# A change to a kernel

A Trainium2 kernel in raw Bass. Each change is traced through the code before it is run; then its result is given, and at the end why.

## The inputs

From the reference program:

~~~python
kernel_name = 'mk_flamingo_gated_d2_seqx_r8_c36bc8'
~~~

The reference program's inputs, by name, type and shape:

~~~text
x: float32 [8, 56, 128]
ctx_1024: float32 [8, 1500, 128]
g_xattn: float32 [2]
g_ffn: float32 [2]
L0_xattn_Wq: float32 [128, 128]
L0_xattn_bq: float32 [128]
L0_xattn_Wk: float32 [128, 128]
L0_xattn_bk: float32 [128]
L0_xattn_Wv: float32 [128, 128]
L0_xattn_bv: float32 [128]
L0_xattn_Wo: float32 [128, 128]
L0_xattn_bo: float32 [128]
L0_ffn_Wr: float32 [128, 8]
L0_ffn_W1: float32 [8, 128, 512]
L0_ffn_b1: float32 [8, 512]
L0_ffn_W2: float32 [8, 512, 128]
L0_ffn_b2: float32 [8, 128]
L1_xattn_Wk: float32 [128, 128]
L1_xattn_Wv: float32 [128, 128]
L1_xattn_bv: float32 [128]
L1_xattn_Wq: float32 [128, 128]
L1_xattn_bq: float32 [128]
L1_xattn_Wo: float32 [128, 128]
L1_xattn_bo: float32 [128]
L1_ffn_w1: float32 [512, 128]
L1_ffn_conv_w: float32 [512, 1, 3]
L1_ffn_conv_b: float32 [512]
L1_ffn_w2: float32 [128, 512]
~~~

## The kernel

This version passes the check below. Parts that the changes do not touch are left out, as marked.

~~~python
import concourse.bass as bass
from concourse import mybir
from contextlib import ExitStack
NB, SQ, D = 8, 56, 128
SK = 1500
NTOK = NB * SQ
H, DH = 16, 8
KT, NT = 125, 12
CH, NCH = 500, 3
TPC = NT // NCH
HQ = H * SQ
QG, GC = 4, 224
# ... lines 13 to 16 left out
TT, NTT = 112, 4
E, F, FC = 8, 512, 4
SP1 = SQ + 2
MAGIC = 12582912.0
# ... lines 21 to 33 left out
def flamingo_kernel(nc, x_d, ctx_d, early_d, late_d, w1_d, w2_d, out_d):
    fp32, f32r, bf16 = mybir.dt.float32, mybir.dt.float32r, mybir.dt.bfloat16
    ALU, ACT, AX = mybir.AluOpType, mybir.ActivationFunctionType, mybir.AxisListType
    with ExitStack() as ctx:
        def sb(name, shape, dt=fp32):
            return ctx.enter_context(nc.sbuf_tensor(name, shape, dt))
        sems = {}
        def sem(name):
            if name not in sems:
                sems[name] = ctx.enter_context(nc.semaphore(name))
            return sems[name]
# ... lines 45 to 49 left out
        def la(name):
            a, n = LATE[name]
            return late[:, a:a + n]
# ... lines 53 to 61 stand in the diff
        q_hi = sb("q_hi", [128, NTOK], f32r)
        q_lo = sb("q_lo", [128, NTOK], f32r)
        qd_hi = sb("qd_hi", [128, 2, HQ], f32r)
        qd_lo = sb("qd_lo", [128, 2, HQ], f32r)
        q_st = sb("q_st", [128, 2, HQ], f32r)
        rowmax = sb("rowmax", [128, RT * NCH])
        negmax = sb("negmax", [128, RT])
        negrow = sb("negrow", [RT, 128], f32r)
        o_all = sb("o_all", [128, NB, OC])
        recip = sb("recip", [128, OC])
        o_cur = sb("o_cur", [128, 2, OC])
        w1_sb = sb("w1_sb", [128, E * F])
        x_tok = sb("x_tok", [TT, NTT, D])
        xn = sb("xn", [TT, NTT, D])
        x_T = sb("x_T", [128, NTOK])
        stats = sb("stats", [TT, NTT, 6])
        meanvar = sb("meanvar", [TT, NTT, 2])
        rstd = sb("rstd", [TT, NTT])
        minus_half = sb("minus_half", [TT, NTT])
        tgate = sb("tgate", [128, 4])
        c0 = sb("c0", [128, 1])
        ones = sb("ones", [128, 128])
# ... lines 84 to 94 stand in the diff
               o_all[:, :, :].rearrange("p b c -> p (b c)")[:, 0:FC * NTOK]]
# ... lines 96 to 108 stand in the diff
        SBANK, OBANK, MBANK = 4, 6, 7
        bank_bf = [b.bitcast(bf16) for b in bank]
        xq_view = ctx_nat[0:TT, 0, 0:NTT * D // 2].bitcast(bf16).rearrange("p (k d) -> p k d", k=NTT)
# ... lines 112 to 117 stand in the diff
        w1_v = w1_d.rearrange("e d f -> d e f")
        w2_v = w2_d.rearrange("e (c p) d -> p e c d", p=128)
        PIECES = [("T", 0), ("K", 0), ("V", 0), ("T", 1), ("K", 1), ("V", 1), ("T", 2), ("K", 2), ("V", 2)]
        PER_T = [2, 2, 3, 2, 2, 3, 2, 2, 3]
        FIRST = [sum(PER_T[:t]) for t in range(len(PER_T))]
        SROWS = RT * NCH
# ... lines 124 to 128 left out
        def steps(eng, body, queries=lambda: None):
# ... lines 130 to 133 left out
            body(0, 1, True, True, True)
            with eng.Fori(1, NB // 2 - 1) as r:
                body(r, 0, True, True, True)
# ... lines 137 to 142 stand in the diff
            eng.wait_ge(s, n)
        block = ctx.enter_context(nc.Block())
        @block.sync
        def _(sp):
            sp.dma_start(x_tok[:, :, :], x_v).then_inc(sem("x_loaded"), 16)
            sp.dma_start(early[:, :], early_d).then_inc(sem("early_loaded"), 16)
            for n in range(2):
                sp.dma_start(ctx_nat[0:KT, n, :], ctx_v[n, :, :]).then_inc(sem(f"ctx_loaded{n}"), 16)
            sp.wait_ge(sem("ones"), 1)
            n = 2 * QG * SK // KT
            sp.dma_start(k_st[96:97, :, :, :].bitcast(fp32).rearrange("p a g (t k) -> p (a g t) k", k=KT), ones[0:n, 0:KT])\
                .then_inc(sem("k_ones"), 16)
            def body(r, par, attn, rows, keys):
# ... lines 156 to 159 left out
                if rows:
                    wait(sp, sem("st_done"), NT * b)
                    sp.wait_ge(sem("k_lo_done"), NCH * (b + 2))
# ... lines 163 to 166 left out
                if rows:
                    sp.wait_ge(sem("qd_done"), b + 2)
                    for g in range(QG):
                        for blk, part in enumerate((qd_hi, qd_lo, qd_hi)):
                            if load and (g, blk) == (QG - 1, 2):
                                sp.wait_ge(sem("t_done"), NCH * (b + 3))
                            sp.dma_start(q_st[32 * blk:32 * blk + 32, o, GC * g:GC * g + GC].bitcast(fp32),
                                         part[32 * g:32 * g + 32, o, GC * g:GC * g + GC].bitcast(fp32))\
                                .then_inc(sem(f"q_stacked{o}"), 16)
                if load:
                    if not rows:
                        sp.wait_ge(sem("t_done"), NCH * (b + 3))
                    sp.dma_start(ctx_nat[0:KT, par, :], ctx_v[n, :, :]).then_inc(sem(f"ctx_loaded{par}"), 16)
                if rows:
                    sp.wait_ge(sem("negrow_done"), b + 2)
                    sp.dma_start(q_st[96:97, o, :].bitcast(fp32).rearrange("a (m c) -> a m c", m=RT),
                                 negrow[:, :].bitcast(fp32)).then_inc(sem(f"q_stacked{o}"), 16)
# ... lines 184 to 196 stand in the diff
        @block.tensor
        def _(pe):
            mm, tp = nc.tensor.matmul, nc.tensor.transpose
            def transpose_x(name):
                pe.wait_ge(sem(f"{name}_xn"), 1)
                for k in range(NTT):
                    last = tp(bank[MBANK][:, TT * k:TT * k + TT], xn[:, k, :], ident[0:TT, 0:TT])
                last.then_inc(sem(f"{name}_xnT"), 1)
            def back_to_tokens(name, src):
                pe.wait_ge(sem(f"{name}_y"), 1)
                for k in range(NTT):
                    last = tp(bank[MBANK][0:TT, D * k:D * k + D], src[:, TT * k:TT * k + TT], ident)
                last.then_inc(sem(f"{name}_yT"), 1)
            pe.wait_ge(sem("early_loaded"), 16)
            def queries():
                transpose_x("ln0")
                pe.wait_ge(sem("ln0_xT"), 1)
                mm(bank[OBANK][:, 0:NTOK], ea("wq"), x_T[:, :], start=True, stop=True).then_inc(sem("q_mm"), 1)
            def piece(b, r, par, kind, j, rows, keys):
# ... lines 216 to 219 left out
                if kind == "T" and keys:
# ... lines 221 to 224 left out
                    if not early_step:
                        wait(pe, sem("v_done"), NCH * (b + 1) + j)
# ... lines 227 to 232 left out
                if kind == "K" and keys:
                    pe.wait_ge(sem("ctx_T_done"), NCH * n + j + 1)
                    if early_step and (b, j) == (-2, 2):
                        pe.wait_ge(sem("k_lo_done"), 1)
                    if early_step and (b, j) == (-1, 0):
                        pe.wait_ge(sem("k_lo_done"), NCH)
                    mm(m[:, 0:CH], ea("wk"), ctx_T[:, par, CH * j:CH * j + CH], start=True, stop=True)\
                        .then_inc(sem("k_mm"), 1)
                if kind == "V" and rows:
                    if keys:
                        pe.wait_ge(sem("k_lo_done"), NCH * n + j + 1)
                    else:
                        wait(pe, sem("v_done"), NCH * (b + 1) + j)
# ... lines 246 to 251 left out
            def values(b, par, t):
                pe.wait_ge(sem("exp_done"), NT * b + t + 1)
                if t == 0:
                    pe.wait_ge(sem("v_done"), NCH * (b + 1))
# ... lines 256 to 270 left out
            def body(r, par, attn, rows, keys):
# ... lines 272 to 274 left out
                for t in range(NT):
                    rows_t = iter(range(FIRST[t], FIRST[t] + PER_T[t]) if rows and t < len(PER_T) else ())
                    def row_chunk():
# ... lines 278 to 281 left out
                        if u == 0:
                            pe.wait_ge(sem("k_hi_done"), NCH * (b + 2))
# ... lines 284 to 286 left out
                        mm(bank[SBANK + u % 2][:, 0:CH], qd_hi[:, o, 128 * c:128 * c + 128],
                           k_hi[:, o, CH * m:CH * m + CH], start=True, stop=True).then_inc(sem("row_mm"), 1)
                    if attn:
                        if t == 0:
                            if isinstance(b, int) and b == 0:
                                pe.wait_ge(sem("k_ones"), 16)
                                pe.wait_ge(sem("v_done"), NCH)
                                pe.wait_ge(sem("k_lo_done"), 2 * NCH)
                            pe.wait_ge(sem(f"k_stacked{par}"), 16 * 12 * (r + 1))
                            pe.wait_ge(sem(f"q_stacked{par}"), 16 * 13 * (r + 1))
                        wait(pe, sem("exp_done"), NT * b + t - 1)
# ... lines 298 to 301 left out
                        last.then_inc(sem("st_done"), 1)
# ... lines 303 to 305 left out
                    elif later:
                        values(b - 1, o, NT - 1)
# ... lines 308 to 311 left out
                    if rows and t == 9:
                        pe.wait_ge(sem("max_done"), b + 2)
                        tp(bank[SBANK][0:RT, 0:128], negmax[:, :], ident).then_inc(sem("max_T"), 1)
                    if later and t == 10:
                        if rows:
                            pe.wait_ge(sem("v_done"), NCH * (b + 2))
                        else:
# ... lines 319 to 327 stand in the diff
            for s in range(6):
                a = VC * (s // 3) + SQ * (s % 3)
                last = mm(bank[5][:, 0:NTOK], la("woslot")[:, D * s:D * s + D], o_all[:, :, a:a + SQ],
# ... lines 331 to 336 stand in the diff
                last = mm(bank[6][0:TT, E * k:E * k + E], x_T[:, TT * k:TT * k + TT], la("wr"), start=True, stop=True)
            last.then_inc(sem("logits"), 1)
            pe.wait_ge(sem("w1_loaded"), 16)
            def up(e):
                for c in range(FC):
                    if e >= 1:
                        pe.wait_ge(sem("gelu_done"), FC * (e - 1) + c + 1)
                    mm(bank[c][:, 0:NTOK], w1_sb[:, F * e + 128 * c:F * e + 128 * c + 128], x_T[:, :],
                       start=True, stop=True).then_inc(sem("up_mm"), 1)
            def down(e):
                if e >= 2:
                    pe.wait_ge(sem("mix_done"), e - 1)
                pe.wait_ge(sem("gelu_done"), FC * (e + 1))
                h = hid[e % 2]
                for k in range(NTT):
                    for c in range(FC):
# ... lines 353 to 358 stand in the diff
                last = tp(bank[7][0:E, TT * k:TT * k + TT], rt[:, 3, k, :], ident[0:TT, 0:TT])
            last.then_inc(sem("gates_T"), 1)
            pe.wait_ge(sem("gate_T"), 1)
            for k in range(NTT):
                last = mm(bank[6][0:TT, D * k:D * k + D], gate_T[:, TT * k:TT * k + TT], la("b2")[0:E, :], start=True, stop=True)
            last.then_inc(sem("b2_mm"), 1)
            pe.wait_ge(sem("w2_loaded"), 16)
            for e in range(1, E):
# ... lines 367 to 412 stand in the diff
                    if n >= 2:
                        pe.wait_ge(sem("p_T"), n - 1)
                    for i in range(TPC):
                        t = TPC * j + i
# ... lines 417 to 432 stand in the diff
            mm(bank[1][:, 0:NTOK], la("wo1"), v1_T, start=True, stop=True).then_inc(sem("att1_mm"), 1)
            back_to_tokens("att1", y_T)
            pe.wait_ge(sem("xq_done"), 1)
            pe.wait_ge(sem("ident_bf"), 1)
            for k in range(NTT):
                last = tp(bank_bf[2][:, TT * k:TT * k + TT], xq_view[:, k, :], ident_bf[0:TT, 0:TT])
# ... lines 439 to 441 left out
            for k in range(NTT):
                last = mm(bank[3][:, TT * k:TT * k + TT], ones[0:TT, :], xn[:, k, 0:TT], start=True, stop=True)
            last.then_inc(sem("xs_mm"), 1)
            pe.wait_ge(sem("xq_T"), 1)
            pe.wait_ge(sem("fw1_q"), 1)
            for c in range(FC):
                mm(bank[4 + c][:, 0:NTOK], fw1_q[:, 128 * c:128 * c + 128], xqT_view, start=True, stop=True)\
                    .then_inc(sem("h1_mm"), 1)
            for k in range(NTT):
                if k == 0:
                    pe.wait_ge(sem("silu_done"), FC)
                    pe.wait_ge(sem("h1_read"), FC)
# ... lines 454 to 473 stand in the diff
            act.wait_ge(sem("early_loaded"), 16)
            A(tgate[:, :], ea("gates"), ACT.Tanh).then_inc(sem("tgate"), 1)
            def queries():
                act.wait_ge(sem("ln0_xnT"), 1)
                A(x_T[:, :], bank[MBANK][:, 0:NTOK], ACT.Copy).then_inc(sem("ln0_xT"), 1)
            def piece(b, r, par, kind, j, rows, keys):
# ... lines 480 to 482 left out
                if kind == "T" and keys:
                    act.wait_ge(sem("t_done"), NCH * n + j + 1)
                    A(ctx_T[:, par, CH * j:CH * j + CH], m[:, 0:CH], ACT.Copy).then_inc(sem("ctx_T_done"), 1)
                if kind == "K" and keys:
                    act.wait_ge(sem("k_mm"), NCH * n + j + 1)
# ... lines 488 to 491 left out
                    A(k_hi[:, par, CH * j:CH * j + CH], m[:, 0:CH], ACT.Identity, bias=ea("bk")).then_inc(sem("k_hi_done"), 1)
                if kind == "V" and rows:
                    act.wait_ge(sem("v_mm"), NCH * (b + 1) + j + 1)
                    if j == 0:
                        wait(act, sem("pv_done"), NT * b)
# ... lines 497 to 504 stand in the diff
            def body(r, par, attn, rows, keys):
                b = 2 * r + par
                for t in range(NT):
                    if attn:
                        act.wait_ge(sem("st_done"), NT * b + t + 1)
                        wait(act, sem("pv_done"), NT * b + t - 2 + t % 2)
                        A(probs[0:KT, t % 3, :].rearrange("p (a c) -> p a c", a=2),
                          ps_all[0:KT, 2 * (t % 2):2 * (t % 2) + 2, 0:2 * GC], ACT.Exp).then_inc(sem("exp_done"), 1)
                    if t < len(PIECES):
                        piece(b, r, par, *PIECES[t], rows, keys)
                    if rows and t == 9:
                        act.wait_ge(sem("max_T"), b + 2)
                        if not isinstance(b, int) or b >= 0:
# ... lines 518 to 528 stand in the diff
            A(rt[:, 1, :, :], rt[:, 0, :, :], ACT.Exp).then_inc(sem("exp_logits"), 1)
            act.wait_ge(sem("gates_T"), 1)
            A(gate_T[:, :], bank[7][0:E, 0:NTOK], ACT.Copy).then_inc(sem("gate_T"), 1)
            act.wait_ge(sem("norm_done"), NB)
            act.wait_ge(sem("att0_mm"), 1)
            for e in range(E):
                for c in range(FC):
                    act.wait_ge(sem("up_mm"), FC * e + c + 1)
                    if e >= 2 and c == 0:
# ... lines 538 to 543 stand in the diff
            A(qp_T, bank[6][:, 0:NTOK], ACT.Identity, bias=la("bq1")).then_inc(sem("qp_T"), 1)
            act.wait_ge(sem("qt_mm"), 1)
# ... lines 546 to 571 stand in the diff
            A(y_T[:, :], bank[1][:, 0:NTOK], ACT.Identity, bias=la("bo1")).then_inc(sem("att1_y"), 1)
            act.wait_ge(sem("xq_tp"), 1)
# ... lines 574 to 585 stand in the diff
            chain = [0]
            def link(ins):
                chain[0] += 1
                ins.then_inc(sem("dve_chain"), 1)
                dve.wait_ge(sem("dve_chain"), chain[0])
            def layernorm(name):
                for k in range(NTT):
                    last = V.bn_stats(stats[:, k, :], x_tok[:, k, :])
                link(last)
                for k in range(NTT):
                    last = V.bn_aggr(meanvar[:, k, :], stats[:, k, :])
                last.then_inc(sem(f"{name}_var"), 1)
                dve.wait_ge(sem(f"{name}_rstd"), 1)
                for k in range(NTT):
                    last = V.tensor_scalar(xn[:, k, :], x_tok[:, k, :], meanvar[:, k, 0:1], rstd[:, k:k + 1],
                                           ALU.subtract, ALU.mult)
                last.then_inc(sem(f"{name}_xn"), 1)
# ... lines 603 to 612 left out
            def queries():
# ... lines 614 to 616 left out
                V.tensor_tensor(q_lo[:, :], q_f[:, :], q_hi[:, :].bitcast(fp32), ALU.subtract).then_inc(sem("q_parts"), 1)
            def out_to_sbuf(b, par):
                dve.wait_ge(sem("pv_done"), NT * (b + 1))
                m = bank[OBANK]
                V.tensor_copy(o_cur[:, par, :], m[:, 0:OC]).then_inc(sem("o_done"), 1)
            def normalise(b, par):
                dve.wait_ge(sem("den_mm"), b + 1)
                m = bank[MBANK]
                V.reciprocal(recip[:, :], m[:, 0:OC]).then_inc(sem("recip_done"), 1)
                dve.wait_ge(sem("recip_done"), b + 1)
                V.tensor_tensor(o_all[:, b, :], o_cur[:, par, :], recip[:, :], ALU.mult).then_inc(sem("norm_done"), 1)
            def body(r, par, attn, rows, keys):
                b = 2 * r + par
                later = attn and not (isinstance(b, int) and b == 0)
                for t in range(NT):
# ... lines 632 to 638 left out
                    if t < len(PIECES):
                        kind, j = PIECES[t]
                        if kind == "K" and keys:
                            dve.wait_ge(sem("k_hi_done"), NCH * (b + 2) + j + 1)
# ... lines 643 to 645 left out
                    if rows and t == len(PER_T) - 1:
                        dve.wait_ge(sem("row_done"), SROWS * (b + 2))
                        V.tensor_reduce(negmax[:, :], rowmax[:, :].rearrange("p (c m) -> p c m", m=NCH), AX.X, ALU.max,
                                        negate=True).then_inc(sem("max_done"), 1)
# ... lines 650 to 654 left out
            def add_back(name, gate):
                dve.wait_ge(sem(f"{name}_yT"), 1)
                for k in range(NTT):
                    last = V.scalar_tensor_tensor(x_tok[:, k, :], bank[MBANK][0:TT, D * k:D * k + D], tgate[0:TT, gate:gate + 1],
                                                  x_tok[:, k, :], ALU.mult, ALU.add)
                link(last)
# ... lines 661 to 667 left out
            V.tensor_tensor(rt[:, 0, :, :], lg, bc(small[:, 0, :]), ALU.subtract).then_inc(sem("rel_logits"), 1)
            dve.wait_ge(sem("rel_logits"), 1)
            link(V.tensor_scalar(rt[:, 2, :, :], rt[:, 0, :, :], 0.0, None, ALU.is_ge))
            link(V.tensor_tensor(rt[:, 2, :, :], rt[:, 2, :, :],
                                 ea("first")[0:TT, :].unsqueeze(1).to_broadcast([TT, NTT, E]), ALU.mult))
            link(V.tensor_reduce(small[:, 1, :], rt[:, 2, :, :], AX.X, ALU.max))
            link(V.tensor_tensor(rt[:, 2, :, :], rt[:, 2, :, :], bc(small[:, 1, :]), ALU.is_equal))
            dve.wait_ge(sem("exp_logits"), 1)
            link(V.tensor_reduce(small[:, 2, :], rt[:, 1, :, :], AX.X, ALU.add))
            link(V.reciprocal(small[:, 3, :], small[:, 2, :]))
            link(V.tensor_scalar(small[:, 4, :], small[:, 3, :], tgate[0:TT, 2:3], None, ALU.mult))
            V.tensor_tensor(rt[:, 3, :, :], rt[:, 2, :, :], bc(small[:, 4, :]), ALU.mult).then_inc(sem("gates"), 1)
            dve.wait_ge(sem("b2_mm"), 1)
# ... lines 681 to 725 stand in the diff
            link(V.reciprocal(small[:, 6, :], small[:, 5, :]))
            link(V.tensor_scalar(small[:, 6, :], small[:, 6, :], 127.0, None, ALU.mult))
            for k in range(NTT):
                last = V.tensor_scalar(xn[:, k, :], xn[:, k, :], small[:, 6, k:k + 1], MAGIC, ALU.mult, ALU.add)
            link(last)
            xn_flat = xn[:, :, :].rearrange("p k d -> p (k d)")
            link(V.tensor_scalar(xn_flat, xn_flat, MAGIC, 127.0, ALU.subtract, ALU.min))
            V.tensor_scalar(xq_view.rearrange("p k d -> p (k d)"), xn_flat, -128.0, None, ALU.max).then_inc(sem("xq_done"), 1)
            dve.wait_ge(sem("xq_done"), 1)
            link(V.tensor_scalar(small[:, 7, :], small[:, 5, :], wsc[0:TT, 4:5], 1.0 / 127.0, ALU.mult, ALU.mult))
# ... lines 736 to 771 stand in the diff
            G = nc.gpsimd
            G.memset(minus_half[:, :], -0.5).then_inc(sem("minus_half"), 1)
            pool.wait_ge(sem("minus_half"), 1)
            def rsqrt(name):
                pool.wait_ge(sem(f"{name}_var"), 1)
                G.tensor_scalar(rstd[:, :], meanvar[:, :, 1], 1e-5, None, ALU.add).then_inc(sem(f"{name}_eps"), 1)
# ... lines 778 to 783 stand in the diff
            pool.wait_ge(sem("q_parts"), 1)
            pool.dma_start(late[:, :], late_d).then_inc(sem("late_loaded"), 16)
            pool.dma_start(w1_sb[:, :].rearrange("p (e f) -> p e f", e=E), w1_v).then_inc(sem("w1_loaded"), 16)
            def body(r, par, attn, rows, keys):
                b = 2 * r + par
                o = 1 - par
                if keys:
# ... lines 791 to 793 left out
                    for k, (dst, src) in enumerate(((qd_hi, q_hi), (qd_lo, q_lo))):
                        s = src[:, :].bitcast(fp32).rearrange("p (b q) -> p b q", b=NB)[:, b + 2, :]
                        last = G.tensor_tensor(dst[:, par, :].rearrange("p (h q) -> p h q", h=H),
                                               s.unsqueeze(1).to_broadcast([128, H, SQ]), mask, ALU.mult)
# ... lines 798 to 810 stand in the diff
    from concourse.bass_utils import run_bass_kernel_spmd as run
    a = {k: np.asarray(v) for k, v in inputs.items()}
    f4 = np.float32
    def pack(table, n, parts):
        out = np.zeros((128, n), f4)
        for name, arr in parts.items():
            at, w = table[name]
            out[:arr.shape[0], at:at + w] = arr
# ... lines 819 to 830 left out
        for row in ([32 * g + DH * i] if g < 4 else [32 * (g - 4) + DH * i, 32 * (g - 2) + DH * i]):
# ... lines 832 to 857 left out
~~~

## The check

Each version is built for the chip and then run in the instruction-level simulator with its race detector on. The run must end, and the outputs must be finite and agree with the reference within bounds. A version can fail by a data race, a semaphore race, a deadlock, NaN or inf, wrong values, a read of memory that it has not written, or a refusal by the build. The simulator fills memory that was never written with NaN and refuses most reads of bytes that still belong to an earlier tile.

## Change 1, to the kernel above

~~~diff
--- before.py
+++ after.py
@@ -53,9 +53,6 @@
         ident = ea("ident")
         ctx_nat = sb("ctx_nat", [128, 2, NT * D])
         ctx_T = sb("ctx_T", [128, 2, SK])
-        k_hi = sb("k_hi", [128, 2, SK], f32r)
-        k_lo = sb("k_lo", [128, 2, SK], f32r)
-        k_st = sb("k_st", [128, 2, QG, SK], f32r)
         v_aug = sb("v_aug", [128, 2, NT, VG, 32])
         probs = sb("probs", [128, 3, HQ])
         q_f = sb("q_f", [128, NTOK])
@@ -84,11 +81,19 @@
         small = sb("small", [TT, 8, NTT])
         rt = sb("rt", [TT, 4, NTT, E])
         gate_T = sb("gate_T", [E, NTOK])
-        den1 = sb("den1", [128, 3])
+        den1 = sb("den1", [128, 2, 3])
+        magic = sb("magic", [128, 1])
         wsc = sb("wsc", [128, 8])
         ident_bf = sb("ident_bf", [128, 128], bf16)
         fw1_q = sb("fw1_q", [128, F], bf16)
         fw2_q = sb("fw2_q", [128, F], bf16)
+        with ExitStack() as layer0:
+            sb0 = lambda name, shape: layer0.enter_context(nc.sbuf_tensor(name, shape, f32r))
+            k_hi = sb0("k_hi", [128, 2, SK])
+            k_lo = sb0("k_lo", [128, 2, SK])
+            k_st = sb0("k_st", [128, 2, QG, SK])
+        ctxT_late = sb("ctxT_late", [128, 2, 2, SK])
+        ctx_late = sb("ctx_late", [128, NB // 2 - 1, 2, NT * D])
         y_T = q_f
         w2_sb = v_aug[:, :, :, :, :].rearrange("p a t g c -> p (a t g c)")[:, 0:E * F]
         hid = [probs[:, 0:2, :].rearrange("p a c -> p (a c)"),
@@ -96,13 +101,14 @@
         v_flat = v_aug[:, :, :, :, :].rearrange("p a t g c -> p (a t g c)")
         p_row = v_flat[:, 0:SK]
         p_T = v_flat[:, 1536:3072]
-        ctx_pair = [ctx_nat[:, :, :], w1_sb[:, 0:2 * NT * D].rearrange("p (b c) -> p b c", b=2)]
+        ctx_pair = [ctx_nat[:, :, :]] + [ctx_late[:, i, :, :] for i in range(NB // 2 - 1)]
+        ctxT_pair = [ctx_T[:, :, :], ctxT_late[:, 0, :, :], ctxT_late[:, 1, :, :], ctx_T[:, :, :]]
         qt_pad = hid[1][:, 0:NB * 64].rearrange("p (b q) -> p b q", q=64)
         qp_T = hid[0][:, 0:NTOK]
         c_nat = hid[0][:, 448:576]
         c_T = hid[0][:, 576:1024].rearrange("p (b q) -> p b q", q=SQ)
         v1_T = hid[0][:, 1024:1472]
-        hconv = v_flat[:, 0:FC * NB * SP1].rearrange("p (c b s) -> p c b s", c=FC, b=NB)
+        hconv = w1_sb[:, 0:FC * NB * SP1].rearrange("p (c b s) -> p c b s", c=FC, b=NB)
         ps = [ctx.enter_context(nc.psum_tensor(f"bank{i}", [128, 512], fp32)) for i in range(4, 8)]
         ps_all = ctx.enter_context(nc.psum_tensor("banks", [128, 4, 512], fp32))
         bank = [ps_all[:, i, :] for i in range(4)] + [p[:, :] for p in ps]
@@ -112,6 +118,7 @@
         xqT_view = ctx_nat[:, 0, 512:512 + NTOK // 2].bitcast(bf16)
         hq_view = ctx_T[0:TT, 0, 0:NTT * F // 2].bitcast(bf16)
         hqT_view = ctx_T[:, 1, 0:FC * NTOK // 2].bitcast(bf16)
+        hq_f32 = w1_sb[0:TT, FC * NB * SP1:FC * NB * SP1 + NTT * F].rearrange("p (k f) -> p k f", k=NTT)
         x_v = x_d.rearrange("(k p) d -> p k d", p=TT)
         out_v = out_d.rearrange("(k p) d -> p k d", p=TT)
         ctx_v = ctx_d.rearrange("b (p t) d -> b p (t d)", t=NT)
@@ -137,6 +144,8 @@
                 body(r, 1, True, True, True)
             body(NB // 2 - 1, 0, True, True, False)
             body(NB // 2 - 1, 1, True, False, False)
+        def piece1_bank(n):
+            return n % 4 if n < 18 else 6 + n % 2
         def wait(eng, s, n):
             if isinstance(n, int) and n <= 0:
                 return
@@ -184,13 +193,10 @@
             steps(sp, body)
             sp.wait_ge(sem("pv_done"), NT * NB)
             sp.dma_start(w2_sb.rearrange("p (e c d) -> p e c d", e=E, c=FC), w2_v).then_inc(sem("w2_loaded"), 16)
+            sp.wait_ge(sem("st_done"), NT * NB)
             for p in range(1, NB // 2):
-                if p == 1:
-                    sp.wait_ge(sem("up_mm"), FC * E)
-                if p >= 2:
-                    sp.wait_ge(sem("pv1_done"), p - 1)
                 for bb in range(2):
-                    sp.dma_start(ctx_pair[p % 2][0:KT, bb, :], ctx_v[2 * p + bb, :, :]).then_inc(sem(f"pair_loaded{p % 2}"), 16)
+                    sp.dma_start(ctx_pair[p][0:KT, bb, :], ctx_v[2 * p + bb, :, :]).then_inc(sem(f"pair_loaded{p}"), 16)
             sp.wait_ge(sem("x4_done"), NTT)
             sp.dma_start(out_v, x_tok[:, :, :]).then_inc(sem("stored"), 16)
             sp.wait_ge(sem("stored"), 16)
@@ -319,9 +325,29 @@
                             pe.wait_ge(sem("recip_done"), b - 1)
                         denominators(b - 1, o)
             steps(pe, body, queries)
+            def ctx_transposes(first, end):
+                for n in range(first, end):
+                    p, bb, j = n // 6, n % 6 // NCH, n % NCH
+                    if n % 6 == 0:
+                        if p == 0:
+                            pe.wait_ge(sem("ctx_loaded0"), 16 * (NB // 2 + 1))
+                            pe.wait_ge(sem("ctx_loaded1"), 16 * (NB // 2 + 1))
+                        else:
+                            pe.wait_ge(sem(f"pair_loaded{p}"), 32)
+                    if n == 12:
+                        pe.wait_ge(sem("gelu_done"), FC * E)
+                    if n >= 4:
+                        pe.wait_ge(sem("ctx1_T"), n - 1 if n >= 20 else n - 3)
+                    for i in range(TPC):
+                        t = TPC * j + i
+                        last = tp(bank[piece1_bank(n)][:, KT * i:KT * i + KT], ctx_pair[p][0:KT, bb, D * t:D * t + D],
+                                  ident[0:KT, 0:KT])
+                    last.then_inc(sem("t1_done"), 1)
             values(NB - 1, 1, NT - 1)
             pe.wait_ge(sem("recip_done"), NB - 1)
+            ctx_transposes(0, 2)
             denominators(NB - 1, 1)
+            ctx_transposes(2, 6)
             pe.wait_ge(sem("late_loaded"), 16)
             mm(bank[4][:, 0:1], la("wo"), ea("bv"), start=True, stop=True).then_inc(sem("c0_mm"), 1)
             pe.wait_ge(sem("norm_done"), NB)
@@ -331,6 +357,7 @@
                           start=(s == 0), stop=(s == 5))
             last.then_inc(sem("att0_mm"), 1)
             back_to_tokens("att0", y_T)
+            ctx_transposes(6, 12)
             transpose_x("ln1")
             pe.wait_ge(sem("ln1_xT"), 1)
             for k in range(NTT):
@@ -353,6 +380,7 @@
                         last = mm(bank[4 + e % 2][0:TT, D * k:D * k + D], h[:, NTOK * c + TT * k:NTOK * c + TT * k + TT],
                                   w2_sb[:, F * e + D * c:F * e + D * c + D], start=(c == 0), stop=(c == FC - 1))
                 last.then_inc(sem("down_mm"), 1)
+            pe.wait_ge(sem("ctx1_T"), 12)
             up(0)
             pe.wait_ge(sem("gates"), 1)
             for k in range(NTT):
@@ -367,46 +395,33 @@
                 up(e)
                 down(e - 1)
             down(E - 1)
+            ctx_transposes(12, 18)
             transpose_x("ln2")
             pe.wait_ge(sem("ln2_xT"), 1)
             mm(bank[6][:, 0:NTOK], la("wq1"), x_T[:, :], start=True, stop=True).then_inc(sem("qp_mm"), 1)
             pe.wait_ge(sem("qp_T"), 1)
             mm(bank[7][:, 0:NTOK], la("wk1"), qp_T, start=True, stop=True).then_inc(sem("qt_mm"), 1)
-            def pair_transposes(p):
-                for bb in range(2):
-                    for j in range(NCH):
-                        n = 6 * p + 3 * bb + j
-                        if bb == 0 and j == 0:
-                            if p == 0:
-                                pe.wait_ge(sem("ctx_loaded0"), 16 * (NB // 2 + 1))
-                                pe.wait_ge(sem("ctx_loaded1"), 16 * (NB // 2 + 1))
-                            else:
-                                pe.wait_ge(sem(f"pair_loaded{p % 2}"), 32 * ((p + 1) // 2))
-                            if p == 0:
-                                pe.wait_ge(sem("qt_pad"), 1)
-                        if n >= 2:
-                            pe.wait_ge(sem("ctx1_T"), n - 1)
-                        for i in range(TPC):
-                            t = TPC * j + i
-                            last = tp(bank[6 + n % 2][:, KT * i:KT * i + KT], ctx_pair[p % 2][0:KT, bb, D * t:D * t + D],
-                                      ident[0:KT, 0:KT])
-                        last.then_inc(sem("t1_done"), 1)
             def pair_scores(p):
                 if p >= 1:
                     pe.wait_ge(sem("exp1_done"), p)
                 else:
                     pe.wait_ge(sem("qt_pad"), 1)
+                    pe.wait_ge(sem("ctx1_T"), 18)
+                if p == 3:
+                    pe.wait_ge(sem("ctx1_T"), 24)
                 for j in range(NCH):
                     for bb in range(2):
-                        pe.wait_ge(sem("ctx1_T"), 6 * p + 3 * bb + j + 1)
-                        last = mm(bank[j][64 * bb:64 * bb + 64, 0:CH], qt_pad[:, 2 * p + bb, :], ctx_T[:, bb, CH * j:CH * j + CH],
-                                  start=True, stop=True)
+                        last = mm(bank[j][64 * bb:64 * bb + 64, 0:CH], qt_pad[:, 2 * p + bb, :],
+                                  ctxT_pair[p][:, bb, CH * j:CH * j + CH], start=True, stop=True)
                 last.then_inc(sem("s1_mm"), 1)
-            pair_transposes(0)
+            def transpose_c(p):
+                pe.wait_ge(sem("c_nat"), p + 1)
+                tp(bank[5][:, 128:256], c_nat, ident).then_inc(sem("c_tp"), 1)
+            pair_scores(0)
+            ctx_transposes(18, 24)
             for p in range(NB // 2):
-                pair_scores(p)
                 if p + 1 < NB // 2:
-                    pair_transposes(p + 1)
+                    pair_scores(p + 1)
                 pe.wait_ge(sem("exp1_done"), p + 1)
                 for j in range(NCH):
                     n = NCH * p + j
@@ -417,16 +432,15 @@
                         last = tp(bank[3 + n % 2][0:KT, 128 * i:128 * i + 128], p_row[:, KT * t:KT * t + KT], ident)
                     last.then_inc(sem("pt_done"), 1)
                 if p >= 1:
-                    pe.wait_ge(sem("c_T"), p)
+                    transpose_c(p - 1)
                 for t in range(NT):
                     if t % TPC == 0:
                         pe.wait_ge(sem("p_T"), NCH * p + t // TPC + 1)
                     for bb in range(2):
                         last = mm(bank[5][64 * bb:64 * bb + 64, 0:D], p_T[0:KT, 128 * t + 64 * bb:128 * t + 64 * bb + 64],
-                                  ctx_pair[p % 2][0:KT, bb, D * t:D * t + D], start=(t == 0), stop=(t == NT - 1))
+                                  ctx_pair[p][0:KT, bb, D * t:D * t + D], start=(t == 0), stop=(t == NT - 1))
                 last.then_inc(sem("pv1_done"), 1)
-                pe.wait_ge(sem("c_nat"), p + 1)
-                tp(bank[5][:, 0:128], c_nat, ident).then_inc(sem("c_tp"), 1)
+            transpose_c(NB // 2 - 1)
             pe.wait_ge(sem("c_T"), NB // 2)
             mm(bank[0][:, 0:NTOK], la("wv1"), c_T, start=True, stop=True).then_inc(sem("v1_mm"), 1)
             pe.wait_ge(sem("v1_T"), 1)
@@ -454,20 +468,22 @@
                 for c in range(FC):
                     last = tp(bank[4 + k][0:TT, 128 * c:128 * c + 128], hid[1][:, NTOK * c + TT * k:NTOK * c + TT * k + TT], ident)
                 last.then_inc(sem("h_tok"), 1)
-            for c in range(FC):
-                if c == 0:
-                    pe.wait_ge(sem("hq_done"), NTT)
-                for k in range(NTT):
-                    last = tp(bank_bf[c][:, TT * k:TT * k + TT], hq_view[:, F * k + 128 * c:F * k + 128 * c + 128],
+            pe.wait_ge(sem("fw2_q"), 1)
+            def hidden_transposes(k):
+                pe.wait_ge(sem("hq_done"), k + 1)
+                for c in range(FC):
+                    last = tp(bank_bf[k][:, TT * c:TT * c + TT], hq_view[:, F * k + 128 * c:F * k + 128 * c + 128],
                               ident_bf[0:TT, 0:TT])
                 last.then_inc(sem("hq_tp"), 1)
-            pe.wait_ge(sem("fw2_q"), 1)
-            pe.wait_ge(sem("hq_T"), FC)
-            for k in range(NTT):
+            hidden_transposes(0)
+            for k in range(NTT):
+                if k + 1 < NTT:
+                    hidden_transposes(k + 1)
+                pe.wait_ge(sem("hq_T"), k + 1)
                 for c in range(FC):
-                    last = mm(bank[4][0:TT, D * k:D * k + D], hqT_view[:, NTOK * c + TT * k:NTOK * c + TT * k + TT],
+                    last = mm(bank[4 + k][0:TT, 0:D], hqT_view[:, FC * TT * k + TT * c:FC * TT * k + TT * c + TT],
                               fw2_q[:, D * c:D * c + D], start=(c == 0), stop=(c == FC - 1))
-            last.then_inc(sem("y2_mm"), 1)
+                last.then_inc(sem("y2_mm"), 1)
         @block.scalar
         def _(act):
             A = nc.scalar.activation
@@ -497,8 +513,6 @@
                         if isinstance(b, int) and b == -1:
                             act.wait_ge(sem("v_const"), 1)
                     mv = m[0:KT, :].rearrange("p (t c) -> p t c", t=TPC)
-                    for i in range(0, TPC, 2):
-                        pass
                     dst = v_aug[0:KT, o, TPC * j:TPC * j + TPC, :, :]
                     A(dst[:, :, 0:5, 0:24], mv[:, :, 0:120].rearrange("p t (g c) -> p t g c", g=5), ACT.Copy)
                     A(dst[:, :, 5, 0:8], mv[:, :, 120:128], ACT.Copy).then_inc(sem("v_done"), 1)
@@ -518,11 +532,20 @@
                             act.wait_ge(sem(f"q_stacked{par}"), 16 * 13 * (r + 1))
                         A(negrow[:, :], bank[SBANK][0:RT, 0:128], ACT.Copy).then_inc(sem("negrow_done"), 1)
             steps(act, body, queries)
+            def evac_ctx(first, end):
+                for n in range(first, end):
+                    act.wait_ge(sem("t1_done"), n + 1)
+                    if n == 18:
+                        act.wait_ge(sem("s1_mm"), 1)
+                    A(ctxT_pair[n // 6][:, n % 6 // NCH, CH * (n % NCH):CH * (n % NCH) + CH],
+                      bank[piece1_bank(n)][:, 0:CH], ACT.Copy).then_inc(sem("ctx1_T"), 1)
+            evac_ctx(0, 6)
             act.wait_ge(sem("c0_mm"), 1)
             A(c0[:, :], bank[4][:, 0:1], ACT.Identity, bias=ea("bo")).then_inc(sem("c0_done"), 1)
             act.wait_ge(sem("c0_done"), 1)
             act.wait_ge(sem("att0_mm"), 1)
             A(y_T[:, :], bank[5][:, 0:NTOK], ACT.Identity, bias=c0[:, :]).then_inc(sem("att0_y"), 1)
+            evac_ctx(6, 12)
             act.wait_ge(sem("ln1_xnT"), 1)
             A(x_T[:, :], bank[MBANK][:, 0:NTOK], ACT.Copy).then_inc(sem("ln1_xT"), 1)
             act.wait_ge(sem("rel_logits"), 1)
@@ -538,6 +561,7 @@
                         act.wait_ge(sem("down_mm"), e - 1)
                     A(hid[e % 2][:, NTOK * c:NTOK * c + NTOK], bank[c][:, 0:NTOK], ACT.Gelu,
                       bias=la("b1")[:, FC * e + c:FC * e + c + 1]).then_inc(sem("gelu_done"), 1)
+            evac_ctx(12, 18)
             act.wait_ge(sem("ln2_xnT"), 1)
             A(x_T[:, :], bank[MBANK][:, 0:NTOK], ACT.Copy).then_inc(sem("ln2_xT"), 1)
             act.wait_ge(sem("qp_mm"), 1)
@@ -546,26 +570,30 @@
             act.wait_ge(sem("qt_zero"), 1)
             A(qt_pad[:, :, 0:SQ], bank[7][:, 0:NTOK].rearrange("p (b q) -> p b q", b=NB), ACT.Copy,
               scale=float(D) ** -0.5).then_inc(sem("qt_pad"), 1)
-            def evac_ctx(p):
-                for bb in range(2):
-                    for j in range(NCH):
-                        n = 6 * p + 3 * bb + j
-                        act.wait_ge(sem("t1_done"), n + 1)
-                        if p >= 1 and bb == 0 and j == 0:
-                            act.wait_ge(sem("s1_mm"), p)
-                        A(ctx_T[:, bb, CH * j:CH * j + CH], bank[6 + n % 2][:, 0:CH], ACT.Copy).then_inc(sem("ctx1_T"), 1)
-            evac_ctx(0)
-            for p in range(NB // 2):
+            def pair_exp(p):
                 act.wait_ge(sem("max1_done"), p + 1)
                 if p >= 1:
                     act.wait_ge(sem("pt_done"), NCH * p)
-                A(p_row.rearrange("p (a c) -> p a c", a=NCH), ps_all[:, 0:NCH, 0:CH], ACT.Exp, bias=den1[:, 0:1],
-                  accum_out=den1[:, 1:2]).then_inc(sem("exp1_done"), 1)
+                A(p_row.rearrange("p (a c) -> p a c", a=NCH), ps_all[:, 0:NCH, 0:CH], ACT.Exp, bias=den1[:, p % 2, 0:1],
+                  accum_out=den1[:, p % 2, 1:2]).then_inc(sem("exp1_done"), 1)
+            def evac_c(p):
+                act.wait_ge(sem("c_tp"), p + 1)
+                A(c_T[:, 2 * p:2 * p + 2, :], bank[5][:, 128:256].rearrange("p (b q) -> p b q", b=2)[:, :, 0:SQ], ACT.Copy)\
+                    .then_inc(sem("c_T"), 1)
+            pair_exp(0)
+            evac_ctx(18, 24)
+            for p in range(NB // 2):
+                for j in range(NCH):
+                    n = NCH * p + j
+                    act.wait_ge(sem("pt_done"), n + 1)
+                    if p >= 1 and j == 0:
+                        act.wait_ge(sem("pv1_done"), p)
+                    A(p_T[0:KT, 512 * j:512 * j + 512], bank[3 + n % 2][0:KT, :], ACT.Copy).then_inc(sem("p_T"), 1)
+                if p >= 1:
+                    evac_c(p - 1)
                 if p + 1 < NB // 2:
-                    evac_ctx(p + 1)
-                act.wait_ge(sem("c_tp"), p + 1)
-                A(c_T[:, 2 * p:2 * p + 2, :], bank[5][:, 0:128].rearrange("p (b q) -> p b q", b=2)[:, :, 0:SQ], ACT.Copy)\
-                    .then_inc(sem("c_T"), 1)
+                    pair_exp(p + 1)
+            evac_c(NB // 2 - 1)
             act.wait_ge(sem("v1_mm"), 1)
             A(v1_T, bank[0][:, 0:NTOK], ACT.Identity, bias=la("bv1")).then_inc(sem("v1_T"), 1)
             act.wait_ge(sem("att1_mm"), 1)
@@ -574,12 +602,23 @@
             A(xqT_view, bank_bf[2][:, 0:NTOK], ACT.Copy).then_inc(sem("xq_T"), 1)
             act.wait_ge(sem("xs_mm"), 1)
             A(x_T[:, :], bank[3][:, 0:NTOK], ACT.Copy).then_inc(sem("xs_row"), 1)
-            for c in range(FC):
+            def silu(c):
                 act.wait_ge(sem("conv_done"), c + 1)
                 A(hid[1][:, NTOK * c:NTOK * c + NTOK], hid[0][:, NTOK * c:NTOK * c + NTOK], ACT.Silu).then_inc(sem("silu_done"), 1)
             for c in range(FC):
-                act.wait_ge(sem("hq_tp"), c + 1)
-                A(hqT_view[:, NTOK * c:NTOK * c + NTOK], bank_bf[c][:, 0:NTOK], ACT.Copy).then_inc(sem("hq_T"), 1)
+                act.wait_ge(sem("h1_read"), c + 1)
+                A(hid[0][:, NTOK * c:NTOK * c + NTOK].rearrange("p (b s) -> p b s", b=NB), hconv[:, c, :, 0:SQ], ACT.Identity,
+                  scale=la("convw")[:, 3 * c:3 * c + 1], bias=la("convb")[:, c:c + 1]).then_inc(sem("tap0"), 1)
+                if c >= 1:
+                    silu(c - 1)
+            silu(FC - 1)
+            act.wait_ge(sem("h_scale"), 1)
+            act.wait_ge(sem("magic"), 1)
+            for k in range(NTT):
+                A(hq_f32[:, k, :], bank[4 + k][0:TT, :], ACT.Identity, scale=small[:, 6, k:k + 1], bias=magic[0:TT, :]).then_inc(sem("h_round"), 1)
+            for k in range(NTT):
+                act.wait_ge(sem("hq_tp"), k + 1)
+                A(hqT_view[:, FC * TT * k:FC * TT * (k + 1)], bank_bf[k][:, 0:FC * TT], ACT.Copy).then_inc(sem("hq_T"), 1)
         @block.vector
         def _(dve):
             V = nc.vector
@@ -681,45 +720,46 @@
             dve.wait_ge(sem("gates"), 1)
             x_flat = x_tok[:, :, :].rearrange("p k d -> p (k d)")
             link(V.tensor_tensor(x_flat, bank[6][0:TT, :], x_flat, ALU.add))
-            for e in range(E):
+            def mix(e):
                 dve.wait_ge(sem("down_mm"), e + 1)
                 for k in range(NTT):
                     last = V.scalar_tensor_tensor(x_tok[:, k, :], bank[4 + e % 2][0:TT, D * k:D * k + D], rt[:, 3, k, e:e + 1],
                                                   x_tok[:, k, :], ALU.mult, ALU.add)
                 last.then_inc(sem("mix_done"), 1)
                 dve.wait_ge(sem("mix_done"), e + 1)
-            layernorm("ln2")
-            V.memset(qt_pad, 0.0).then_inc(sem("qt_zero"), 1)
-            def pair_max(p):
-                dve.wait_ge(sem("s1_mm"), p + 1)
-                V.tensor_reduce(den1[:, 0:1], ps_all[:, 0:NCH, 0:CH], AX.XY, ALU.max, negate=True).then_inc(sem("max1_done"), 1)
-            for p in range(NB // 2):
-                pair_max(p)
-                for j in range(NCH):
-                    n = NCH * p + j
-                    dve.wait_ge(sem("pt_done"), n + 1)
-                    if p >= 1 and j == 0:
-                        dve.wait_ge(sem("pv1_done"), p)
-                    V.tensor_copy(p_T[0:KT, 512 * j:512 * j + 512], bank[3 + n % 2][0:KT, :]).then_inc(sem("p_T"), 1)
-                dve.wait_ge(sem("exp1_done"), p + 1)
-                link(V.reciprocal(den1[:, 2:3], den1[:, 1:2]))
-                dve.wait_ge(sem("pv1_done"), p + 1)
-                V.tensor_scalar(c_nat, bank[5][:, 0:D], den1[:, 2:3], None, ALU.mult).then_inc(sem("c_nat"), 1)
-            add_back("att1", 1)
-            layernorm("ln3")
+            def ternary(i, name, q):
+                link(V.tensor_scalar(la(name), la(name), wsc[:, 6 + i:7 + i], MAGIC, ALU.mult, ALU.add))
+                link(V.tensor_scalar(la(name), la(name), MAGIC, 1.0, ALU.subtract, ALU.min))
+                V.tensor_scalar(q[:, :], la(name), -1.0, None, ALU.max).then_inc(sem(f"{name}_q"), 1)
+            mix(0)
             for i, name in enumerate(("fw1", "fw2")):
                 V.tensor_reduce(wsc[:, i:i + 1], la(name), AX.X, ALU.add, apply_absolute_value=True)\
                     .then_inc(sem("w_abs"), 1)
+            V.tensor_copy(ident_bf[:, :], ident).then_inc(sem("ident_bf"), 1)
+            mix(1)
             dve.wait_ge(sem("w_mean"), 1)
             link(V.tensor_scalar(wsc[:, 4:6], wsc[:, 2:4], 1.0 / (D * F), 1e-5, ALU.mult, ALU.max))
             link(V.reciprocal(wsc[:, 6:8], wsc[:, 4:6]))
-            for i, (name, q) in enumerate((("fw1", fw1_q), ("fw2", fw2_q))):
-                link(V.tensor_scalar(la(name), la(name), wsc[:, 6 + i:7 + i], MAGIC, ALU.mult, ALU.add))
-                link(V.tensor_scalar(la(name), la(name), MAGIC, 1.0, ALU.subtract, ALU.min))
-                V.tensor_scalar(q[:, :], la(name), -1.0, None, ALU.max).then_inc(sem(f"{name}_q"), 1)
-            V.tensor_copy(ident_bf[:, :], ident).then_inc(sem("ident_bf"), 1)
-            def scales(src, row):
-                link(V.tensor_reduce(small[:, 5, :], src, AX.X, ALU.max, apply_absolute_value=True))
+            mix(2)
+            ternary(0, "fw1", fw1_q)
+            mix(3)
+            ternary(1, "fw2", fw2_q)
+            for e in range(4, E):
+                mix(e)
+            layernorm("ln2")
+            for p in range(NB // 2 + 1):
+                if p < NB // 2:
+                    dve.wait_ge(sem("s1_mm"), p + 1)
+                    V.tensor_reduce(den1[:, p % 2, 0:1], ps_all[:, 0:NCH, 0:CH], AX.XY, ALU.max, negate=True)\
+                        .then_inc(sem("max1_done"), 1)
+                if p >= 1:
+                    den = den1[:, (p - 1) % 2, :]
+                    dve.wait_ge(sem("exp1_done"), p)
+                    link(V.reciprocal(den[:, 2:3], den[:, 1:2]))
+                    dve.wait_ge(sem("pv1_done"), p)
+                    V.tensor_scalar(c_nat, bank[5][:, 0:D], den[:, 2:3], None, ALU.mult).then_inc(sem("c_nat"), 1)
+            add_back("att1", 1)
+            layernorm("ln3")
             dve.wait_ge(sem("ln3_xn"), 1)
             link(V.tensor_reduce(small[:, 5, :], xn[:, :, :], AX.X, ALU.max, apply_absolute_value=True))
             link(V.tensor_scalar(small[:, 5, :], small[:, 5, :], 1e-5, None, ALU.max))
@@ -736,36 +776,36 @@
             for k in range(NTT):
                 last = V.tensor_scalar(xn[:, k, 0:TT], ident[0:TT, 0:TT], small[:, 7, k:k + 1], None, ALU.mult)
             last.then_inc(sem("xs_diag"), 1)
-            link(V.memset(hconv, 0.0))
             dve.wait_ge(sem("xs_row"), 1)
+            dve.wait_ge(sem("conv_edges"), 1)
             x_row = x_T[:, :].rearrange("p (b s) -> p b s", b=NB)
             cw, cb = la("convw"), la("convb")
             for c in range(FC):
                 dve.wait_ge(sem("h1_mm"), c + 1)
                 V.tensor_tensor(hconv[:, c, :, 1:1 + SQ], bank[4 + c][:, 0:NTOK].rearrange("p (b s) -> p b s", b=NB),
                                 x_row, ALU.mult).then_inc(sem("h1_read"), 1)
-                dve.wait_ge(sem("h1_read"), c + 1)
+            for c in range(FC):
                 y = hid[0][:, NTOK * c:NTOK * c + NTOK].rearrange("p (b s) -> p b s", b=NB)
-                link(V.tensor_scalar(y, hconv[:, c, :, 0:SQ], cw[:, 3 * c:3 * c + 1], cb[:, c:c + 1], ALU.mult, ALU.add))
+                dve.wait_ge(sem("tap0"), c + 1)
                 link(V.scalar_tensor_tensor(y, hconv[:, c, :, 1:1 + SQ], cw[:, 3 * c + 1:3 * c + 2], y, ALU.mult, ALU.add))
                 V.scalar_tensor_tensor(y, hconv[:, c, :, 2:2 + SQ], cw[:, 3 * c + 2:3 * c + 3], y, ALU.mult, ALU.add)\
                     .then_inc(sem("conv_done"), 1)
             for k in range(NTT):
                 dve.wait_ge(sem("h_tok"), k + 1)
-                link(V.tensor_reduce(small[:, 5, k:k + 1], bank[4 + k][0:TT, :], AX.X, ALU.max, apply_absolute_value=True))
-                link(V.tensor_scalar(small[:, 5, k:k + 1], small[:, 5, k:k + 1], 1e-5, None, ALU.max))
-                link(V.reciprocal(small[:, 6, k:k + 1], small[:, 5, k:k + 1]))
-                link(V.tensor_scalar(small[:, 6, k:k + 1], small[:, 6, k:k + 1], 127.0, None, ALU.mult))
-                t = xn[:, :, :].rearrange("p k d -> p (k d)")
-                link(V.tensor_scalar(t, bank[4 + k][0:TT, :], small[:, 6, k:k + 1], MAGIC, ALU.mult, ALU.add))
-                link(V.tensor_scalar(t, t, MAGIC, 127.0, ALU.subtract, ALU.min))
-                V.tensor_scalar(hq_view[:, F * k:F * k + F], t, -128.0, None, ALU.max).then_inc(sem("hq_done"), 1)
-                dve.wait_ge(sem("hq_done"), k + 1)
+                last = V.tensor_reduce(small[:, 5, k:k + 1], bank[4 + k][0:TT, :], AX.X, ALU.max, apply_absolute_value=True)
+            link(last)
+            link(V.tensor_scalar(small[:, 5, :], small[:, 5, :], 1e-5, None, ALU.max))
+            link(V.reciprocal(small[:, 6, :], small[:, 5, :]))
+            V.tensor_scalar(small[:, 6, :], small[:, 6, :], 127.0, None, ALU.mult).then_inc(sem("h_scale"), 1)
             link(V.tensor_scalar(small[:, 7, :], small[:, 5, :], wsc[0:TT, 5:6], 1.0 / 127.0, ALU.mult, ALU.mult))
             link(V.tensor_scalar(small[:, 7, :], small[:, 7, :], tgate[0:TT, 3:4], None, ALU.mult))
-            dve.wait_ge(sem("y2_mm"), 1)
-            for k in range(NTT):
-                V.scalar_tensor_tensor(x_tok[:, k, :], bank[4][0:TT, D * k:D * k + D], small[:, 7, k:k + 1],
+            for k in range(NTT):
+                dve.wait_ge(sem("h_round"), k + 1)
+                link(V.tensor_scalar(hq_f32[:, k, :], hq_f32[:, k, :], MAGIC, 127.0, ALU.subtract, ALU.min))
+                V.tensor_scalar(hq_view[:, F * k:F * k + F], hq_f32[:, k, :], -128.0, None, ALU.max).then_inc(sem("hq_done"), 1)
+            for k in range(NTT):
+                dve.wait_ge(sem("y2_mm"), k + 1)
+                V.scalar_tensor_tensor(x_tok[:, k, :], bank[4 + k][0:TT, 0:D], small[:, 7, k:k + 1],
                                        x_tok[:, k, :], ALU.mult, ALU.add).then_inc(sem("x4_done"), 1)
         @block.gpsimd
         def _(pool):
@@ -778,6 +818,7 @@
                 pool.wait_ge(sem(f"{name}_eps"), 1)
                 G.tensor_tensor(rstd[:, :], rstd[:, :], minus_half[:, :], ALU.pow).then_inc(sem(f"{name}_rstd"), 1)
             G.memset(ones[:, :], 1.0).then_inc(sem("ones"), 1)
+            G.memset(magic[:, :], MAGIC).then_inc(sem("magic"), 1)
             rsqrt("ln0")
             mask = ea("mask").unsqueeze(2).to_broadcast([128, H, SQ])
             pool.wait_ge(sem("early_loaded"), 16)
@@ -798,13 +839,15 @@
                     last.then_inc(sem("qd_done"), 1)
             steps(pool, body)
             rsqrt("ln1")
-            rsqrt("ln2")
-            pool.wait_ge(sem("ln3_var"), 1)
-            G.tensor_scalar(rstd[:, :], meanvar[:, :, 1], 1e-5, None, ALU.add).then_inc(sem("ln3_eps"), 1)
-            pool.wait_ge(sem("ln3_eps"), 1)
-            G.tensor_tensor(rstd[:, :], rstd[:, :], minus_half[:, :], ALU.pow).then_inc(sem("ln3_rstd"), 1)
             pool.wait_ge(sem("w_abs"), 2)
             G.partition_all_reduce(wsc[:, 2:4], wsc[:, 0:2], 128, bass.bass_isa.ReduceOp.add).then_inc(sem("w_mean"), 1)
+            pool.wait_ge(sem("up_mm"), FC * E)
+            G.memset(hconv[:, :, :, 0], 0.0)
+            G.memset(hconv[:, :, :, SP1 - 1], 0.0).then_inc(sem("conv_edges"), 1)
+            pool.wait_ge(sem("down_mm"), E)
+            G.memset(qt_pad, 0.0).then_inc(sem("qt_zero"), 1)
+            rsqrt("ln2")
+            rsqrt("ln3")
 def kernel(**inputs):
     import numpy as np
     import concourse.bacc as bacc
~~~

### Trace

1. The diff, hunk by hunk.
 - Allocation: `k_hi`, `k_lo`, `k_st` move into a nested stack that closes, then `ctxT_late` and `ctx_late` are allocated. `den1` becomes [128,2,3] and `magic` is new.
 - Views: `ctx_pair` and `ctxT_pair` get four entries each. `hconv` moves to `w1_sb`, and `hq_f32` is new there.
 - `piece1_bank`: `n % 4` below 18, else `6 + n % 2`.
 - SP: pair loads go to `pair_loaded1..3`, after `st_done`.
 - PE: `ctx_transposes` is spread through layer 0, the experts and layer 1. `transpose_c` writes bank 5 columns 128:256. The hidden transposes and y2 become per k.
 - ACT: `evac_ctx`, `pair_exp`, the `p_T` copies, `evac_c`, `tap0` and `h_round`.
 - DVE: mixes interleaved with weight rounding, a skewed pair loop, a split convolution.
 - Pool: `magic`, `conv_edges`, `qt_zero`, reordered rsqrt calls.

2. Space. The freed bytes per partition are 12000 + 12000 + 48000 = 72000. The new tensors take 2·2·1500·4 = 24000 and 3·2·1536·4 = 36864, together 60864, inside the freed range. `ctxT_late` lies over `k_hi`/`k_lo`, `ctx_late` over `k_st`. Can a load overwrite keys still in use? SP waits `st_done` ≥ 96 and `pv_done` ≥ 96. The score matmuls are the readers of `k_st`, and PE waited `k_stacked` and `k_ones` before them. ACT writes `ctxT_late` only after `t1_done`, later on PE than every row and score matmul. Closed.

3. `w1_sb` views. `hconv` takes 4·8·58 = 1856 columns; `hq_f32` ends at 1856 + 2048 = 3904 of 4096. Pool waits `up_mm` ≥ 32 before the edge memsets, so the weights are no longer needed. DVE waits `conv_edges` before it fills the middle columns, and ACT waits `h1_read` before tap 0. Both edges and middle are written before any tap reads them.

4. Early transposes. n = 0..3 use banks 0..3; `values(NB - 1, 1, NT - 1)` has waited `exp_done` ≥ 96, so the score banks are drained. n = 4 waits `ctx1_T` ≥ 1, n = 5 waits ≥ 2, n = 11 waits ≥ 8: always the evacuation of n − 4. `up(0)` is preceded by `ctx1_T` ≥ 12. n = 12 waits `gelu_done` ≥ 32 before reusing bank 0. ACT's order (six evacuations, c0, att0_y, six more) matches PE's, so neither blocks the other.

5. Late transposes. n = 18 uses bank 6, n = 19 bank 7; `qt_pad` has been waited in `pair_scores(0)`, so ACT's reads of both are over. n = 20 waits `ctx1_T` ≥ 19. ACT's evacuation 18 overwrites `ctx_T` for pair 3, after `s1_mm` ≥ 1, when pair 0's scores have read it. `pair_scores(3)` waits ≥ 24. No gap here.

6. Expert phase and Pool. DVE runs mix(0), then two `w_abs` increments. Pool, after ln1, waits 2 and gives `w_mean`, which DVE needs after mix(1). There is no cycle, since Pool's later `up_mm` and `down_mm` waits stand behind that. `la("fw1")` was loaded before PE passed `late_loaded`, and DVE is behind PE through `down_mm`. `qt_pad` is in `hid[1]`; its zeroing waits `down_mm` ≥ 8, after the last expert's read.

7. Pair loop progress. p = 0: PE runs `pair_scores(1)` after `exp1_done` ≥ 1, then three probability transposes (banks 3, 4, 3), then PV into bank 5. ACT copies `p_T` to 3, then runs `pair_exp(1)` after `max1_done` ≥ 2. p = 1: `pair_scores(2)` waits `exp1_done` ≥ 2, which ACT has given; `transpose_c(0)` waits `c_nat` ≥ 1, which DVE gives after `pv1_done` ≥ 1. p = 3: no new scores; PV, then `transpose_c(3)`, and ACT's final `evac_c(3)`. No deadlock. `den1` alternates rows, and DVE takes the reciprocal of pair 0 before max(2) reuses row 0. `c_nat` for pair 1 is written after `pv1_done` ≥ 2, which follows `transpose_c(0)`'s read.

8. Bank 5 in that loop. The removed block held `pe.wait_ge(sem("c_T"), p)` before PV. What replaces it? `transpose_c(p - 1)`, which waits `c_nat` ≥ p. That orders DVE's read of columns 0:128 before PE's next PV, but not ACT's read of the transpose.
 At p = 1 PE issues `tp(bank[5][:, 128:256], c_nat, ident)`, then
 `last = mm(bank[5][64 * bb:64 * bb + 64, 0:D], ...)` for t = 0..11, gated by `p_T` ≥ 4, 5, 6.
 ACT does the three copies giving `p_T` = 4, 5, 6, and only then `evac_c(0)`: it waits `c_tp` ≥ 1 and reads `bank[5][:, 128:256]`.
 Does any PE wait demand `c_T` ≥ 1 before PV(1)? `c_T` is waited only at `NB // 2`, after the loop. Does ACT wait for `pv1_done` ≥ 2 before `evac_c(0)`? Its last such wait is `pv1_done` ≥ 1, at j = 0. Nothing orders the two.

9. Do disjoint columns make it legal? The read covers columns 128:256 and the matmuls write 0:128: no byte is shared. Yet both touch bank 5 over all four quadrants, as bb = 0 and 1 cover partitions 0 to 127. The Trainium skill's PSUM page states that a TensorE write and a ScalarE read of one bank and quadrant at once collide even at disjoint columns, with no arbitration. Overlap is also the natural timing: the third copy releases t = 8..11, eight matmuls, just as ACT turns to `evac_c`. The same recurs at p = 2 and p = 3. This is an unordered bank conflict.

10. The other bank 5 accesses. `transpose_c(1)` writes 128:256 at p = 2; ACT's `evac_c(0)` precedes `pair_exp(2)` on ACT, and PE waited `exp1_done` ≥ 3, so that pair is ordered. h1 later writes bank 5 behind `c_T` ≥ 4.

11. The last FFN. `tap0` c is written by ACT, DVE waits `tap0` ≥ c + 1, and `silu` waits `conv_done`. Banks 4..7: DVE's maxima end before `h_scale`, ACT rounds, and DVE's `hq_done` follows `h_round`. PE waits `hq_done` ≥ k + 1 before the y2 matmul into bank 4 + k. Bank k is evacuated under `hq_tp`/`hq_T` ≥ k + 1. `hqT_view` holds 4·112 columns per k on both sides. ACT's scale and bias are [P,1] operands, which the engine takes. Nothing is open.

12. Weighing. Space, aliases, waits and shapes hold. The one fault is in bank 5: the dropped `c_T` wait leaves PV(p) and `evac_c(p − 1)` unordered from p = 1. The forecast is a data race in the form of a PSUM bank conflict. The remaining doubt is whether the detector judges PSUM by bank or only by bytes, since by bytes the two are disjoint.

Verdict before the run: it fails with a data race (chance of passing: 27 in 100).

### Result

The version failed with a data race.

~~~text
PsumBankConflict: PSUM bank conflict (core 0): Activation READ(bank5) and the earlier PE WRITE(bank5) both use PSUM bank 1, partitions 0-31, and nothing orders them: the earlier instruction is PE instruction #1738 and engine Activation is only synchronized with PE instructions through #1729.
Prior Instruction I-2374 :  PE Matmult wait:S[p_T]>=5 out=[dt.float32@bank5_set:[[512, 64], [1, 128]]] in=[dt.float32@ctx_late_set+512:[[9216, 125], [1, 128]], dt.float32@v_aug_set+2048:[[4608, 125], [1, 64]]] start_tensor_calc=False stop_tensor_calc=False tile_size=(128, 64) tile_position=(0, 0) 
Current Instruction I-3215 : ACT Activation wait:S[c_tp]>=1 out=[dt.float32@probs_set+576:[[2688, 128], [1, 112]]] in=[dt.float32@bank5_set+128:[[512, 128], [64, 2], [1, 56]], 0, 1, 0] func=ActivationFunctionType.Copy  update:S[c_T]++1
~~~

## Trying a fix

Step 8 found this. The earlier write, #1738 (`p_T`>=5), is PV's t = 4, bb = 0; I-3215 is `evac_c`, ordered only through #1729, the transpose. `c_T` >= p between `transpose_c(p - 1)` and PV supplies the order; at p = 3 it also protects `evac_c(2)` from `transpose_c(3)`.

~~~diff
--- before.py
+++ after.py
@@ -434,4 +434,5 @@
                 if p >= 1:
                     transpose_c(p - 1)
+                    pe.wait_ge(sem("c_T"), p)
                 for t in range(NT):
                     if t % TPC == 0:
~~~

The wait holds PV(p) until `evac_c(p - 1)` has read bank 5. No cycle arises: ACT's three `p_T` copies need only `pt_done` and `pv1_done` >= p, both given before it, and `evac_c(p - 1)` needs the transpose issued just ahead of it. Bank 5 reads by DVE are then ordered too. The remaining risk is a fault in the last FFN, such as rounding on ACT, that the first stop hid. Chance of passing: 88 in 100.

The patched version passed the check.

The run confirms that `c_T` >= p ahead of PV(p) clears the conflict and that no deadlock or second fault stood behind it; the patched version was not run on a chip. This cures the fault. It restores the wait that the change dropped, one line later, and gives up the overlap of PV(p) with `evac_c(p - 1)`. Putting the transpose in a single separate bank could keep that overlap, but `transpose_c(3)` would still have to be ordered after `evac_c(2)`.

## Why change 1 failed

The rule, from the message and the Trainium skill's PSUM page alike, is that two engines' accesses to one bank and quadrant must be ordered, whatever the columns. Before the change, `pe.wait_ge(sem("c_T"), p)` protected these lines.

On a chip the run would go wrong when the two overlap: the skill page measured PSUM_COLLISION and wrong read data even at disjoint columns.

The trace in hindsight. Steps 8 and 9 decided it, and they hold. "The one fault" in step 12 is too narrow: the dropped wait left more than PV(p) unordered. The 60864 of 72000 bytes, 3904 of 4096 columns, the `ctx1_T` thresholds, `p_T` 4, 5, 6 and the 448 columns per k all hold.

Step 10 left out two accesses. `transpose_c(3)` waits only `c_nat` ≥ 4, which DVE gives after `exp1_done` ≥ 4 and `pv1_done` ≥ 4, and both can be reached before ACT runs `evac_c(2)`. Its write is to the same columns which that read takes, so a detector that judges by bytes would have had a race too (not run). DVE's `c_nat` read of `bank[5][:, 0:D]` for pair 1 waits only `exp1_done` ≥ 2 and `pv1_done` ≥ 2. It is also unordered with `evac_c(0)`, and two readers collide by the PSUM page (not run). The same holds for the reads for pairs 2 and 3 against `evac_c(1)` and `evac_c(2)`. In the patched version PV(p) waits for `evac_c(p - 1)`, and both accesses come after PV(p), so both are ordered.

The doubt in step 12, bank or bytes, is settled: the message reports a bank conflict at disjoint columns. No step that decided the case rested on left-out lines.

To carry over. When a change places a second result in unused columns of a PSUM bank and drops the wait that came with the old placement, check that every other engine's access to that bank and quadrant is still ordered, reads against reads included.
